# A change to a kernel

A Trainium2 kernel in raw Bass. Each change is traced through the code before it is run; then its result is given, and at the end why.

## The kernel

This version passes the check below. Parts that the changes do not touch are left out, as marked.

~~~python
from contextlib import ExitStack
import concourse.bass as bass
import numpy as np
from concourse import mybir
F32 = mybir.dt.float32
F32R = mybir.dt.float32r
BF16 = mybir.dt.bfloat16
ALU = mybir.AluOpType
ACT = mybir.ActivationFunctionType
AX_X = mybir.AxisListType.X
P = 128
BANK = 512
KIB = 1024
# ... lines 14 to 16 left out
    def take(self, name, shape, dt=F32):
        size = int(np.prod(shape[1:])) * mybir.dt.size(dt)
        size = -(-size // 32) * 32
        assert self.at + size <= self.end, (name, self.at, size, self.end)
        t = self.nc.alloc_sbuf_tensor_at(name, shape, dt, offset=self.at)
        self.at += size
        return t
# ... lines 24 to 27 left out
def low_part(dve, lo, src, hi):
    return dve.tensor_tensor(lo, src, hi.bitcast(F32), ALU.subtract)
def perceiver_block(nc, x, ctx, ctxT, wq, wk, wkT, wv, wo, gq, gk, w_attn, b_qk, b_v, w_proj, b_proj,
                    wguT, wpT, out):
    B, TQ, DM = x.shape
    TK, CD = ctx.shape[1], ctx.shape[2]
    HD = gq.shape[0]
    H = wq.shape[1] // HD
# ... lines 36 to 38 left out
    KC = CD // P
    HQ = H * TQ
    GH = BANK // HD
    NG = H // GH
    TT = -(-TK // P)
# ... lines 44 to 52 left out
    assert HD == P and HQ == 2 * BANK and NT == BANK and DM == BANK and KC == 2 and MT == 4 and NG == 4
    with ExitStack() as whole:
        def sem(name):
            return whole.enter_context(nc.semaphore(name))
        ps = whole.enter_context(nc.psum_tensor("ps", [P, 8 * BANK], F32))
        def bank(i, n=1):
            return ps[:, i * BANK:(i + n) * BANK]
        qk_dram = nc.dram_tensor("qk_scratch", [B, P, KC * HQ], F32, kind="Internal").ap()
# ... lines 61 to 67 stand in the diff
        resid = lasting.take("resid", [P, MT, DM])
        gain = lasting.take("gain", [P, 1])
# ... lines 70 to 73 left out
        h_rstd = lasting.take("h_rstd", [P, MT])
        keys = Region(nc, lasting_end, keys_end)
# ... lines 76 to 83 stand in the diff
        k_log = keys.take("k_log", [P, H])
# ... lines 85 to 91 stand in the diff
        q_n = work.take("q_n", [P, 2, BANK])
        wq_raw = work.take("wq_raw", [P, 2, KD, BANK])
# ... lines 94 to 99 left out
        q_sq = work.take("q_sq", [P, 2, BANK])
        q_rstd = work.take("q_rstd", [P, MT * NG, GH])
# ... lines 102 to 108 stand in the diff
        first_row = [sum(rows[:t]) for t in range(TT)]
        assert rows[0] == rows[1] and 3 * P // 4 < rows[0] <= P
# ... lines 111 to 119 stand in the diff
        w_q = work.take("w_q", [P, BANK], BF16)
        w_out = work.take("w_out", [P, BANK], BF16)
# ... lines 122 to 125 left out
        ring = work.take("ring", [P, RING, HQ])
        p_hi = work.take("p_hi", [P, 2, HQ], F32R)
        p_lo = work.take("p_lo", [P, 2, HQ], F32R)
        col_max = work.take("col_max", [P, HQ])
        run_sum = work.take("run_sum", [P, HQ])
        col_sum = work.take("col_sum", [P, HQ])
        recip = work.take("recip", [P, HQ])
        pc_out = work.take("pc_out", [P, KC, HQ])
        NH3 = 3
        over = Region(nc, lasting_end, keys_end)
        wv_raw = over.take("wv_raw", [P, 2, KC, BANK])
        wo_raw = over.take("wo_raw", [P, 2, GH, DM])
        pc_raw0 = over.take("pc_raw0", [P, B, KC, GH * TQ])
        pc_raw1 = over.take("pc_raw1", [P, B, KC, GH * TQ])
        pc_raw = (pc_raw0, pc_raw1)
        value_work = Region(nc, keys_end, top)
# ... lines 142 to 156 left out
        work = Region(nc, keys_end, attn_end)
# ... lines 158 to 181 left out
        work = Region(nc, keys_end, top)
# ... lines 183 to 192 left out
        y_out = nc.alloc_sbuf_tensor_at("y_out", [P, MT, DM], F32, offset=keys_end)
# ... lines 194 to 206 left out
        pieces = []
        for j in range(NJ):
            for k in range(4):
                pieces.append((wgu_v[:, k, j * BANK:(j + 1) * BANK], tern_dram[:, 3 * j, k]))
            for k in range(4):
                pieces.append((wgu_v[:, k, FF + j * BANK:FF + (j + 1) * BANK], tern_dram[:, 3 * j + 1, k]))
# ... lines 213 to 221 stand in the diff
        x_in = [sem(f"x_in{m}") for m in range(MT)]
        gq_in, gk_in, gain_done = sem("gq_in"), sem("gk_in"), sem("gain_done")
# ... lines 224 to 234 left out
        fold_mm, fold_dve, fold_act, fold_kept = sem("fold_mm"), sem("fold_dve"), sem("fold_act"), sem("fold_kept")
        fold_out = [sem(f"fold_out{c}") for c in range(KC)]
        cT_in = [sem(f"cT_in{i}") for i in range(3)]
        cn_in = [sem(f"cn_in{i}") for i in range(3)]
        fq_in = sem("fq_in")
        cT_hi_done, cT_lo_done = sem("cT_hi_done"), sem("cT_lo_done")
        cn_hi_done, cn_lo_done = sem("cn_hi_done"), sem("cn_lo_done")
        fq_hi_done, fq_lo_done = sem("fq_hi_done"), sem("fq_lo_done")
        keys_mm, k_squared, k_summed, k_var = sem("keys_mm"), sem("k_squared"), sem("k_summed"), sem("k_var")
        k_guessed, k_refined = sem("k_guessed"), sem("k_refined")
        scores_mm, scaled, maxed, max_spread = sem("scores_mm"), sem("scaled"), sem("maxed"), sem("max_spread")
        shifted, exped, p_hi_done, p_lo_done = sem("shifted"), sem("exped"), sem("p_hi_done"), sem("p_lo_done")
        summed, sum_spread, sum_guessed, sum_refined = (
# ... lines 248 to 254 stand in the diff
        wo_in = [sem(f"wo_in{i}") for i in range(2)]
        wv_hi_done, wv_lo_done, wo_hi_done, wo_lo_done = (
# ... lines 257 to 321 left out
        width = GH * TQ
        def pe_program(pe):
            for m in range(MT):
                if m == 0:
                    pe.wait_ge(consts, 3)
# ... lines 327 to 333 left out
            def fold(g, c):
# ... lines 335 to 338 left out
                half = slice(c * P, (c + 1) * P)
# ... lines 340 to 344 left out
            for n in range(NQT + 3):
                g, m = divmod(n, MT)
                if n < NQT:
                    cols = slice(m * P, (m + 1) * P)
# ... lines 349 to 354 left out
                    for k in range(KD):
                        if m == 0:
                            pe.wait_ge(wq_lo_done, KD * g + k + 1)
                        done = products(pe, bank(Q_BANKS[n % 3]), xT_hi[:, k, cols], xT_lo[:, k, cols],
# ... lines 359 to 368 left out
                    t.then_inc(q_turned, 1)
                if MT + 2 <= n < NQT + 2 and n % MT in (2, 3):
# ... lines 371 to 377 stand in the diff
                    pe.wait_ge(wk_lo_done, KC * NG)
                pe.wait_ge(*free[kb])
                for k in range(KC):
                    done = products(pe, bank(kb), cT_hi[:, i, k], cT_lo[:, i, k],
                                    wk_hi[:, k, cols], wk_lo[:, k, cols], k == 0, k == KC - 1)
                done.then_inc(keys_mm, 1)
                free[kb] = (k_squared, NG * s + g + 1)
            def ternary_groups(i):
                pe.wait_ge(consts, 6)
                pe.wait_ge(w_abs_sgn, 2 * i + 1)
                pe.wait_ge(*free[0])
                pe.matmul(bank(0), group_ones[:], w_abs[:], start=True, stop=True).then_inc(w_groups, 1)
# ... lines 390 to 396 stand in the diff
                    if s > 0:
# ... lines 398 to 404 stand in the diff
                b, t, n = tiles[v]
                if c2 == 0:
                    pe.wait_ge(p_lo_done, v + 1)
                    pe.wait_ge(cn_lo_done, v + 1)
                if t == 0 and b > 0:
                    pe.wait_ge(evacuated, evacuations(b - 1, c2) if b - 1 < B - 2 else evacuations(b - 1))
                cc = slice(c2 * P, (c2 + 1) * P)
                for half in range(2):
                    hh = slice(half * BANK, (half + 1) * BANK)
                    done = products(pe, bank(AV_BANK + c2 * 2 + half), cn_hi[0:n, v % 2, cc], cn_lo[0:n, v % 2, cc],
                                    p_hi[0:n, v % 2, hh], p_lo[0:n, v % 2, hh], t == 0, t == TT - 1)
                done.then_inc(av_mm, 1)
            for s in range(N + LAG_AV):
                v = s - LAG_AV
                for g in range(NG):
                    if s < N:
                        key_bank(s, g)
                    if g < 2 and 1 < s <= N:
                        scores(s - 1, g)
                    if g == 3 and s in piece_at:
                        ternary_groups(piece_at[s])
# ... lines 426 to 433 left out
            for head in range(H + 1):
# ... lines 435 to 451 left out
                if heads == [0]:
                    pe.wait_ge(evacuated, evacuations(B - 1))
                for m in range(MT if heads else 0):
                    cols = slice(m * P, (m + 1) * P)
# ... lines 456 to 490 left out
            def values(m):
                bk = 6 + m % 2
                cols = slice(m * P, (m + 1) * P)
# ... lines 494 to 545 left out
            def output(m):
                cols = slice(m * P, (m + 1) * P)
# ... lines 548 to 619 left out
            def down(f):
# ... lines 621 to 623 left out
                for m in range(MT):
                    cols = slice(m * P, (m + 1) * P)
# ... lines 626 to 650 left out
        def dve_program(dve):
# ... lines 652 to 663 left out
            def low_turned(m, bk, hi, lo, r):
                cols = slice(m * P, (m + 1) * P)
# ... lines 666 to 671 left out
            def low_wkT(g, c):
                half = slice(c * P, (c + 1) * P)
                dve.wait_ge(wkT_hi_done, KC * g + c + 1)
                low_part(dve, wkT_lo[:, :, half], wkT_raw[:, g % 2, :, half],
                         wkT_hi[:, :, half]).then_inc(wkT_lo_done, 1)
            def low_wk(i):
                k, cols = i // NG, slice(i % NG * BANK, (i % NG + 1) * BANK)
                dve.wait_ge(wk_hi_done, i + 1)
                low_part(dve, wk_lo[:, k, cols], wk_raw[:, i % 2], wk_hi[:, k, cols]).then_inc(wk_lo_done, 1)
            def fold_copy(g, c):
                dve.wait_ge(fold_mm, GH * (KC * g + c) + 1)
                if g > 0:
                    dve.wait_ge(fold_out[c], 16 * g)
                    dve.wait_ge(fold_kept, KC * (g - 1) + c + 1)
                j = GH * (KC * g + c)
                dve.tensor_copy(folded[:, c, :, 0, :], bank(F_BANKS[j % 3]).rearrange(
                    "p (b q) -> p b q", b=B)).then_inc(fold_dve, 1)
# ... lines 689 to 706 left out
            for n in range(NQT + 3):
                g, m = divmod(n, MT)
                if n >= 3:
# ... lines 710 to 712 left out
                    cols = slice(mi * P, (mi + 1) * P)
# ... lines 714 to 741 left out
                if n % 2 and wk_pieces < KC * NG:
                    low_wk(wk_pieces)
                    wk_pieces += 1
            def ring_slot(s):
# ... lines 746 to 760 stand in the diff
                dve.tensor_reduce(k_sum[0:n, i, (NG - 1) * GH:], sq[0:n].rearrange("p (h d) -> p h d", h=GH),
                                  AX_X, ALU.add).then_inc(k_summed, 1)
# ... lines 763 to 776 left out
            def scale_scores(s):
                n = tiles[s][2]
                dve.wait_ge(scores_mm, s + 1)
                dve.wait_ge(k_refined, 3 * (s + 1))
                if s >= RING:
                    dve.wait_ge(p_lo_done, s - RING + 1)
                    dve.wait_ge(summed, sum_count(s - RING))
# ... lines 784 to 787 left out
            def track_max(s):
# ... lines 789 to 792 left out
                if t == 1:
                    if b == 0:
                        dve.wait_ge(consts, 8)
                    else:
                        dve.wait_ge(max_spread, b)
                    dve.tensor_tensor(run_max[0:n], ring_slot(s - 1), ring_slot(s), ALU.max).then_inc(maxed, 1)
                else:
                    dve.wait_ge(maxed, max_count(s - 1))
                    dve.tensor_tensor(run_max[0:n], run_max[0:n], ring_slot(s), ALU.max).then_inc(maxed, 1)
            def subtract_max(u):
                b, t, n = tiles[u]
                if t == 0:
                    dve.wait_ge(max_spread, b + 1)
                    dve.wait_ge(maxed, max_count(b * TT + TT - 1))
                dve.tensor_tensor(ring_slot(u), ring_slot(u), col_max[0:n], ALU.subtract).then_inc(shifted, 1)
            def numerator_lo(u):
                n = tiles[u][2]
                dve.wait_ge(p_hi_done, u + 1)
                low_part(dve, p_lo[0:n, u % 2], ring_slot(u), p_hi[0:n, u % 2]).then_inc(p_lo_done, 1)
            def track_sum(u):
# ... lines 813 to 816 left out
                if t == 1:
                    if b == 0:
                        dve.wait_ge(consts, 9)
# ... lines 820 to 825 left out
            def sum_refine(b):
                dve.wait_ge(sum_guessed, 2 * (b + 1))
                dve.wait_ge(pc_stored, 16 * b)
                dve.tensor_tensor(pc_out[:, 0], col_sum[:], recip[:], ALU.mult).then_inc(sum_refined, 1)
                dve.wait_ge(sum_refined, 2 * b + 1)
                dve.scalar_tensor_tensor(out=recip[:], in0=pc_out[:, 0], scalar=2.0, in1=recip[:],
                                         op0=ALU.subtract, op1=ALU.mult, reverse0=True).then_inc(sum_refined, 1)
                dve.wait_ge(sum_refined, 2 * b + 2)
            def evacuate(b):
                if b < B - 2:
                    for c2 in range(KC):
                        dve.wait_ge(av_mm, KC * b * TT + KC * (TT - 1) + c2 + 1)
                        dve.tensor_tensor(pc_out[:, c2], bank(AV_BANK + 2 * c2, 2), recip[:],
                                          ALU.mult).then_inc(evacuated, 1)
                else:
                    dve.wait_ge(av_mm, KC * TT * (b + 1))
                    for g in range(NG):
                        cols = slice(g * width, (g + 1) * width)
                        to = slice((g - 2) * width, (g - 1) * width) if b == B - 1 else cols
                        dst = pc_raw[g][:, b] if g < 2 else pc_out[:, :, to]
                        dve.tensor_tensor(
                            dst, bank(AV_BANK, 4).rearrange("p (c n) -> p c n", c=KC)[:, :, cols],
                            recip[:, cols].unsqueeze(1).broadcast_to([P, KC, width]), ALU.mult).then_inc(evacuated, 1)
            def ternary_round(i):
                first = 5 * i
                dve.wait_ge(w_mean, i + 1)
                dve.tensor_scalar(w_scale[:], w_scale[:], 1e-8, None, ALU.max).then_inc(w_steps, 1)
                dve.wait_ge(w_steps, first + 1)
                if i > 0:
                    dve.wait_ge(w_out_done, i)
                dve.scalar_tensor_tensor(out=w_q[:], in0=w_scale[:], scalar=257.0 / 512.0, in1=w_abs[:],
                                         op0=ALU.mult, op1=ALU.is_lt).then_inc(w_steps, 1)
                dve.wait_ge(w_steps, first + 2)
                dve.tensor_tensor(w_q[:], w_q[:], w_scale[:], ALU.mult).then_inc(w_steps, 1)
                dve.wait_ge(w_steps, first + 3)
                dve.tensor_tensor(w_q[:], w_q[:], w_abs[:], ALU.subtract).then_inc(w_steps, 1)
                dve.wait_ge(w_steps, first + 4)
                dve.tensor_tensor(w_q[:], w_q[:], w_abs[:], ALU.add).then_inc(w_steps, 1)
                dve.wait_ge(w_steps, first + 5)
                dve.wait_ge(w_abs_sgn, 2 * (i + 1))
                if i > 0:
                    dve.wait_ge(w_stored, 16 * i)
                dve.tensor_tensor(w_out[:], w_q[:], w_sgn[:], ALU.mult).then_inc(w_out_done, 1)
            def low_head_weights(head):
                g, h, i = head // GH, head % GH, head % NH3
                dve.wait_ge(wv_hi_done, head + 1)
                low_part(dve, wv_lo[:, i], wv_raw[:, g % 2, :, h * HD:(h + 1) * HD], wv_hi[:, i]).then_inc(wv_lo_done, 1)
# ... lines 873 to 894 stand in the diff
                    track_sum(u)
# ... lines 896 to 911 stand in the diff
            def low_pc(head):
                g, h, i = head // GH, head % GH, head % NH3
                qs = slice(h * TQ, (h + 1) * TQ)
                for k in range(KC):
                    dve.wait_ge(pc_hi_done, KC * head + k + 1)
                    low_part(dve, pc_lo[:, i, k], pc_raw[g % 2][:, :, k, qs], pc_hi[:, i, k]).then_inc(pc_lo_done, 1)
            def low_wa(n, k):
                i = [(0, 0), (1, 0), (0, 1), (1, 1), (0, 2), (1, 2), (0, 3), (1, 3)].index((n, k)) \
# ... lines 920 to 925 stand in the diff
            for head in range(H):
                dve.wait_ge(oT_hi_done, head + 1)
                low_part(dve, oT_lo[:, head % 2], bank(head % 2), oT_hi[:, head % 2]).then_inc(oT_lo_done, 1)
# ... lines 929 to 977 left out
            def causal_probs(m):
# ... lines 979 to 984 left out
                if m == 0:
                    dve.wait_ge(consts, 12)
# ... lines 987 to 1030 left out
            for m in range(MT):
# ... lines 1032 to 1036 left out
                cols = slice(m * P, (m + 1) * P)
# ... lines 1038 to 1074 left out
        def act_program(act):
            act.preload_act_table_set("natural_log_exp_and_others")
            def high_turned(m, bk, hi, r):
                act.wait_ge(ln_turned, r * MT + m + 1)
                act.copy(hi[:, :, m * P:(m + 1) * P], bank(bk).rearrange("p (k t) -> p k t", k=KD)).then_inc(ln_hi, 1)
            def high_wq(g, k):
# ... lines 1081 to 1084 left out
                act.copy(wq_hi[:, g % 2, k], wq_raw[:, g % 2, k]).then_inc(wq_hi_done, 1)
            def high_wkT(g, c):
                half = slice(c * P, (c + 1) * P)
# ... lines 1088 to 1091 left out
                act.copy(wkT_hi[:, :, half], wkT_raw[:, g % 2, :, half]).then_inc(wkT_hi_done, 1)
            def high_wk(i):
                k, cols = i // NG, slice(i % NG * BANK, (i % NG + 1) * BANK)
                act.wait_ge(wk_in[i % 2], 16 * (i // 2 + 1))
                act.copy(wk_hi[:, k, cols], wk_raw[:, i % 2]).then_inc(wk_hi_done, 1)
            def fold_copies(g, c):
                if g > 0:
                    act.wait_ge(fold_out[c], 16 * g)
                    act.wait_ge(fold_kept, KC * (g - 1) + c + 1)
                for h in range(1, GH):
                    j = GH * (KC * g + c) + h
                    act.wait_ge(fold_mm, j + 1)
                    act.copy(folded[:, c, :, h, :], bank(F_BANKS[j % 3]).rearrange(
                        "p (b q) -> p b q", b=B)).then_inc(fold_act, 1)
                act.wait_ge(fold_dve, KC * g + c + 1)
                act.wait_ge(fold_act, 3 * (KC * g + c + 1))
                first = c * HQ + g * GH * TQ
                act.dma_start(qk_dram[1:B, :, first:first + GH * TQ].rearrange("b p n -> p b n"),
                              folded[:, c, 1:B].rearrange("p b h q -> p b (h q)")).then_inc(fold_out[c], 16)
# ... lines 1111 to 1117 left out
            for n in range(NQT + 3):
# ... lines 1119 to 1130 left out
                if g + 1 < NG:
# ... lines 1132 to 1143 left out
                if n % 2 and wk_pieces < KC * NG:
                    high_wk(wk_pieces)
                    wk_pieces += 1
            def ring_slot(s):
# ... lines 1148 to 1170 stand in the diff
                if g == NG - 1:
                    if s > 0:
# ... lines 1173 to 1189 left out
            def exponential(u):
                act.wait_ge(shifted, u + 1)
                act.activation(ring_slot(u), ring_slot(u), ACT.Exp).then_inc(exped, 1)
            def numerator_hi(u):
# ... lines 1194 to 1196 left out
                act.copy(p_hi[0:tiles[u][2], u % 2], ring_slot(u)).then_inc(p_hi_done, 1)
            def sum_log(b):
                act.wait_ge(sum_spread, b + 1)
                if b > 0:
                    act.wait_ge(evacuated, evacuations(b - 1))
                act.activation(recip[:], col_sum[:], ACT.Ln).then_inc(sum_guessed, 1)
            def sum_guess(b):
# ... lines 1204 to 1216 stand in the diff
                if head >= NH3:
                    act.wait_ge(value_mm, head - NH3 + 1)
                act.copy(wv_hi[:, i], wv_raw[:, g % 2, :, h * HD:(h + 1) * HD]).then_inc(wv_hi_done, 1)
                act.wait_ge(wo_in[g % 2], 16 * (g // 2 + 1))
                if head >= NH3:
# ... lines 1222 to 1244 stand in the diff
                    numerator_hi(u)
                if key:
                    key_square(s, 3)
                if s in piece_at:
                    i = piece_at[s]
                    act.wait_ge(w_groups, i + 1)
                    act.activation(w_scale[:], bank(0), ACT.Copy, scale=1.0 / GROUP).then_inc(w_mean, 1)
                if num:
                    high_cn(u)
# ... lines 1254 to 1264 stand in the diff
            def high_pc(head):
                g, h, i = head // GH, head % GH, head % NH3
                qs = slice(h * TQ, (h + 1) * TQ)
# ... lines 1268 to 1270 left out
                if head in (0, GH):
                    act.wait_ge(evacuated, evacuations(B - 1, g))
                if head >= NH3:
                    act.wait_ge(value_mm, head - NH3 + 1)
                for k in range(KC):
                    act.copy(pc_hi[:, i, k], pc_raw[g % 2][:, :, k, qs]).then_inc(pc_hi_done, 1)
            def high_wa(n, k):
                if k == 0:
                    act.wait_ge(wa_in[n], 16)
                act.copy(wa_hi[:, n % 2, k], wa_raw[n][:, k]).then_inc(wa_hi_done, 1)
            act.wait_ge(p_lo_done, N)
            high_pc(0)
            high_pc(1)
            for head in range(H):
# ... lines 1285 to 1287 left out
                act.copy(oT_hi[:, head % 2], bank(head % 2)).then_inc(oT_hi_done, 1)
# ... lines 1289 to 1298 left out
            def widen(blk, k):
                if blk == 0:
                    act.wait_ge(w_bf_in, 16)
                act.copy(wt[:, blk, k], w_bf[:, blk, k]).then_inc(wide_act, 1)
# ... lines 1303 to 1314 left out
            for m in range(MT):
                for g in range(4):
# ... lines 1317 to 1319 left out
                    act.copy(pT[:, g], bank(4 + g % 2)).then_inc(pT_copied, 1)
# ... lines 1321 to 1325 left out
                act.copy(aT_hi[:, :, m * P:(m + 1) * P], bank(6).rearrange("p (k t) -> p k t", k=KD)).then_inc(
# ... lines 1327 to 1339 left out
            for f in range(FT):
# ... lines 1341 to 1348 left out
                act.copy(hT_hi[:, i], hT[:, i]).then_inc(h_hi_done, 1)
# ... lines 1350 to 1355 left out
        def pool_program(pool):
            pool.memset(ident[:], 0.0).then_inc(consts, 1)
            pool.memset(neg_half[:], -0.5).then_inc(consts, 1)
            pool.wait_ge(consts, 1)
            pool.affine_select(out=ident[:], in_=ident[:], compare_op=ALU.not_equal, fill=1.0, base=0,
                               pattern=[[-1, P]], channel_multiplier=1).then_inc(consts, 1)
            pool.memset(group_ones[:], 0.0).then_inc(consts, 1)
            pool.wait_ge(consts, 4)
            for g in range(P // GROUP):
                gs = slice(g * GROUP, (g + 1) * GROUP)
# ... lines 1366 to 1383 stand in the diff
                if n < NQT:
                    pool.wait_ge(q_var, n + 1)
                    pool.tensor_tensor(q_rstd[:, n], q_rstd[:, n], neg_half[:, 0:GH], ALU.pow).then_inc(q_rstd_done, 1)
                if MT + 2 <= n < NQT + 2 and n % MT in (2, 3):
                    keep_first(n // MT - 1, n % MT - 2)
# ... lines 1389 to 1398 stand in the diff
                    if b > 0:
# ... lines 1400 to 1412 stand in the diff
            pool.memset(mask[:], 0.0).then_inc(consts, 1)
            pool.memset(mask_b[:], 0.0).then_inc(consts, 1)
            pool.memset(p_diag[:], 0.0).then_inc(consts, 1)
            pool.wait_ge(consts, 11)
            pool.affine_select(out=mask[:], in_=mask[:], compare_op=ALU.is_ge, fill=NEG, base=0,
                               pattern=[[-1, TQ]], channel_multiplier=1).then_inc(consts, 1)
            pool.affine_select(out=mask_b[:], in_=mask_b[:], compare_op=ALU.is_ge, fill=NEG, base=-TQ,
                               pattern=[[-1, TQ]], channel_multiplier=1).then_inc(consts, 1)
            for m in range(MT):
                inverse_root(m, 1)
            def diagonal_low(m):
                i, hp = m % 2, slice(TQ, P)
                pool.wait_ge(causal_rec, m + 1)
                if m == 0:
                    pool.wait_ge(biased, MT)
                    pool.wait_ge(consts, 12)
# ... lines 1429 to 1469 left out
        def sp_program(sp):
# ... lines 1471 to 1478 left out
            def load_wk(i):
                if i >= 2:
                    sp.wait_ge(wk_lo_done, i - 1)
                sp.dma_start(wk_raw[:, i % 2], wk_v[:, i // NG, i % NG * BANK:(i % NG + 1) * BANK]).then_inc(
# ... lines 1483 to 1495 left out
            for n in range(NQT + 3):
                g, m = divmod(n, MT)
                if m == MT - 1 and g + 2 < NG:
# ... lines 1499 to 1501 left out
                if n % 2 and n // 2 + 2 < KC * NG:
                    load_wk(n // 2 + 2)
            def load_cT(s):
                b, t, n = tiles[s]
                if s >= 3:
                    sp.wait_ge(cT_lo_done, s - 2)
                n = min(P, TK - first_row[t])
                sp.dma_start(cT_raw[:, s % 3, :, 0:n], cT_v[b, :, :, first_row[t]:first_row[t] + n]).then_inc(
                    cT_in[s % 3], 16)
            def load_cn(s):
                b, t, n = tiles[s]
# ... lines 1513 to 1525 stand in the diff
                    sp.wait_ge(wo_lo_done, GH * (g - 1))
                sp.dma_start(wv_raw[:, g % 2], wv_v[:, :, g * BANK:(g + 1) * BANK]).then_inc(wv_in[g % 2], 16)
                sp.dma_start(wo_raw[:, g % 2], wo_v[:, g * GH:(g + 1) * GH, :]).then_inc(wo_in[g % 2], 16)
            def load_pc(g, b0, b1):
                for c2 in range(KC):
                    first = c2 * HQ + g * width
                    sp.dma_start(pc_raw[g % 2][:, b0:b1, c2, :],
                                 pc_dram[b0:b1, :, first:first + width].rearrange("b p n -> p b n")).then_inc(
                                     pc_in[2 * (g % 2) + c2], 16)
            def store_context(b):
                sp.wait_ge(evacuated, evacuations(b))
                dst = pc_dram[b].rearrange("p (k n) -> p k n", k=KC)
                if b < B - 2:
                    sp.dma_start(dst, pc_out[:]).then_inc(pc_stored, 16)
                elif b == B - 2:
                    sp.dma_start(dst[:, :, 2 * width:], pc_out[:, :, 2 * width:]).then_inc(pc_stored, 16)
                else:
                    sp.dma_start(dst[:, :, 2 * width:], pc_out[:, :, 0:2 * width]).then_inc(pc_stored, 16)
# ... lines 1544 to 1546 left out
            for s in range(N + LAG_AV):
                u, v = s - LAG_P, s - LAG_AV
                if s + 3 < N:
                    load_cT(s + 3)
                if 0 <= u + 2 < N:
# ... lines 1552 to 1566 stand in the diff
                    sp.wait_ge(scores_mm, N)
                    sp.wait_ge(max_spread, B)
                    sp.wait_ge(w_stored, 16 * NP)
                    load_v_weights(0)
                    load_v_weights(1)
                if s == N + 1:
# ... lines 1573 to 1582 stand in the diff
            sp.dma_start(bias_qk[:], b_qk).then_inc(bias_in[0], 16)
            sp.dma_start(bias_v[:], b_v.partition_broadcast(P)).then_inc(bias_in[1], 16)
            sp.dma_start(bias_o[:], b_proj.partition_broadcast(P)).then_inc(bias_in[2], 16)
            store_context(B - 1)
            for head in range(H):
                if head in (1, GH + 1):
# ... lines 1589 to 1591 left out
                    sp.wait_ge(pc_stored, 16 * B)
                    load_pc(g + 2, 0, B)
# ... lines 1594 to 1647 left out
~~~

## The check

Each version is built for the chip and then run in the instruction-level simulator with its race detector on. The run must end, and the outputs must be finite and agree with the reference within bounds. A version can fail by a data race, a semaphore race, a deadlock, NaN or inf, wrong values, a read of memory that it has not written, or a refusal by the build. The simulator fills memory that was never written with NaN and refuses most reads of bytes that still belong to an earlier tile.

## Change 1, to the kernel above

~~~diff
--- before.py
+++ after.py
@@ -61,7 +61,8 @@
         pc_dram = nc.dram_tensor("pc_scratch", [B, P, KC * HQ], F32, kind="Internal").ap()
         tern_dram = nc.dram_tensor("ternary_scratch", [P, 3 * NJ, 4, BANK], BF16, kind="Internal").ap()
         base = -(-nc.sbuf_base // 32) * 32
-        lasting_end, keys_end, top = base + 10 * KIB, base + 66 * KIB, nc.sbuf_top // 32 * 32
+        lasting_end = base + 9 * KIB + 256
+        keys_end, top = lasting_end + 56 * KIB, nc.sbuf_top // 32 * 32
         lasting = Region(nc, base, lasting_end)
         ident = lasting.take("ident", [P, P])
         neg_half = lasting.take("neg_half", [P, 16])
@@ -76,8 +77,8 @@
         wk_hi = keys.take("wk_hi", [P, KC, H * HD], F32R)
         wk_lo = keys.take("wk_lo", [P, KC, H * HD], F32R)
         cT_raw = keys.take("cT_raw", [P, 3, KC, P])
-        cT_hi = keys.take("cT_hi", [P, 3, KC, P], F32R)
-        cT_lo = keys.take("cT_lo", [P, 3, KC, P], F32R)
+        cT_hi = keys.take("cT_hi", [P, 4, KC, P], F32R)
+        cT_lo = keys.take("cT_lo", [P, 4, KC, P], F32R)
         sq = keys.take("sq", [P, BANK])
         k_sum = keys.take("k_sum", [P, 2, H])
         k_mean = keys.take("k_mean", [P, 2, H])
@@ -85,7 +86,7 @@
         k_step = keys.take("k_step", [P, H])
         k_rstd = keys.take("k_rstd", [P, 2, H])
         run_max = keys.take("run_max", [P, HQ])
-        fq_raw = keys.take("fq_raw", [P, KC, HQ])
+        fq_raw = keys.take("fq_raw", [P, HQ])
         work = Region(nc, keys_end, top)
         xT_hi = work.take("xT_hi", [P, KD, NT], F32R)
         xT_lo = work.take("xT_lo", [P, KD, NT], F32R)
@@ -102,7 +103,7 @@
         qT_hi = work.take("qT_hi", [P, 2, GH, NT], F32R)
         qT_lo = work.take("qT_lo", [P, 2, GH, NT], F32R)
         folded = work.take("folded", [P, KC, B, GH, TQ])
-        RING = 15
+        RING = 14
         LAG_P = TT + 1
         LAG_AV = TT + 2
         rows = [TK // TT + (t < TK % TT) for t in range(TT)]
@@ -111,9 +112,9 @@
         tiles = [(b, t, rows[t]) for b in range(B) for t in range(TT)]
         N = len(tiles)
         work = Region(nc, keys_end, top)
-        fq_hi = work.take("fq_hi", [P, KC, HQ], F32R)
-        fq_lo = work.take("fq_lo", [P, KC, HQ], F32R)
-        w_raw = work.take("w_raw", [P, 2, BANK])
+        fq_hi = work.take("fq_hi", [P, 2, KC, HQ], F32R)
+        fq_lo = work.take("fq_lo", [P, 2, KC, HQ], F32R)
+        w_raw = work.take("w_raw", [P, BANK])
         w_abs = work.take("w_abs", [P, BANK], BF16)
         w_sgn = work.take("w_sgn", [P, BANK], BF16)
         w_scale = work.take("w_scale", [P, BANK], BF16)
@@ -213,9 +214,10 @@
             for k in range(4):
                 pieces.append((wp_v[:, 4 * j + k, :], tern_dram[:, 3 * j + 2, k]))
         NP = len(pieces)
-        piece_slots = list(range(2, LAG_AV))
-        later = NP - len(piece_slots)
-        piece_slots += [LAG_AV + (2 * i + 1) * (N - LAG_AV) // (2 * later) for i in range(later)]
+        FQ_STEPS = (4, 7)
+        piece_slots = list(range(2, TT + 1))
+        piece_slots += [b * TT + t for b in range(1, B) for t in (3, 5, 8, 10, 12)]
+        piece_slots = sorted(piece_slots + [(B - 1) * TT + 6])
         piece_at = {s: i for i, s in enumerate(piece_slots)}
         assert len(piece_at) == NP and max(piece_at) < N
         consts = sem("consts")
@@ -248,7 +250,7 @@
             sem("summed"), sem("sum_spread"), sem("sum_guessed"), sem("sum_refined"))
         av_mm, evacuated, pc_stored = sem("av_mm"), sem("evacuated"), sem("pc_stored")
         w_in, w_abs_sgn, w_groups, w_mean = (
-            [sem(f"w_in{i}") for i in range(2)], sem("w_abs_sgn"), sem("w_groups"), sem("w_mean"))
+            sem("w_in"), sem("w_abs_sgn"), sem("w_groups"), sem("w_mean"))
         w_steps, w_out_done, w_stored = sem("w_steps"), sem("w_out_done"), sem("w_stored")
         pc_in = [sem(f"pc_in{i}") for i in range(4)]
         wv_in = [sem(f"wv_in{i}") for i in range(2)]
@@ -371,7 +373,7 @@
                     fold(n // MT - 1, n % MT - 2)
             free = {0: (q_normed, 14), 1: (q_normed, 15)}
             def key_bank(s, g):
-                kb, cols, i = g % 2, slice(g * BANK, (g + 1) * BANK), s % 3
+                kb, cols, i = g % 2, slice(g * BANK, (g + 1) * BANK), s % 4
                 if g == 0:
                     pe.wait_ge(cT_lo_done, s + 1)
                 if s == 0 and g == 0:
@@ -390,7 +392,7 @@
                 free[0] = (w_mean, i + 1)
             def scores(s, half):
                 b, t, n = tiles[s]
-                i, hh = s % 3, slice(half * BANK, (half + 1) * BANK)
+                i, hh = s % 4, slice(half * BANK, (half + 1) * BANK)
                 if half == 0:
                     if t == 0:
                         pe.wait_ge(fq_lo_done, KC * (b + 1))
@@ -398,7 +400,7 @@
                         pe.wait_ge(scaled, s)
                 for k in range(KC):
                     done = products(pe, bank(S_BANK + half), cT_hi[:, i, k], cT_lo[:, i, k],
-                                    fq_hi[:, k, hh], fq_lo[:, k, hh], k == 0, k == KC - 1)
+                                    fq_hi[:, b % 2, k, hh], fq_lo[:, b % 2, k, hh], k == 0, k == KC - 1)
                 if half == 1:
                     done.then_inc(scores_mm, 1)
             def weighted_context(v, c2):
@@ -746,15 +748,15 @@
                 return ring[0:tiles[s][2], s % RING]
             def low_cT(s):
                 dve.wait_ge(cT_hi_done, s + 1)
-                low_part(dve, cT_lo[:, s % 3], cT_raw[:, s % 3], cT_hi[:, s % 3]).then_inc(cT_lo_done, 1)
+                low_part(dve, cT_lo[:, s % 4], cT_raw[:, s % 3], cT_hi[:, s % 4]).then_inc(cT_lo_done, 1)
             def low_cn(s):
                 n = tiles[s][2]
                 dve.wait_ge(cn_hi_done, s + 1)
                 low_part(dve, cn_lo[0:n, s % 2], cn_raw[0:n, s % 3], cn_hi[0:n, s % 2]).then_inc(cn_lo_done, 1)
-            def low_fq(b):
-                for k in range(KC):
-                    dve.wait_ge(fq_hi_done, KC * b + k + 1)
-                    low_part(dve, fq_lo[:, k], fq_raw[:, k], fq_hi[:, k]).then_inc(fq_lo_done, 1)
+            def low_fq(b, k):
+                raw = run_max if b == 0 and k == 1 else fq_raw
+                dve.wait_ge(fq_hi_done, KC * b + k + 1)
+                low_part(dve, fq_lo[:, b % 2, k], raw[:], fq_hi[:, b % 2, k]).then_inc(fq_lo_done, 1)
             def key_mean(s):
                 i, n = s % 2, tiles[s][2]
                 dve.wait_ge(k_squared, NG * (s + 1))
@@ -873,22 +875,25 @@
                 dve.wait_ge(wo_hi_done, head + 1)
                 low_part(dve, wo_lo[:, i], wo_raw[:, g % 2, h], wo_hi[:, i]).then_inc(wo_lo_done, 1)
             low_cT(0)
+            low_cT(1)
             for s in range(N + LAG_AV):
                 u, v = s - LAG_P, s - LAG_AV
                 scored, num, av = 0 <= s - 1 < N, 0 <= u < N, 0 <= v < N
                 if s == 0:
                     for c in range(KC):
                         fold_copy(NG - 1, c)
-                    low_fq(0)
+                    for k in range(KC):
+                        low_fq(0, k)
                 if num and tiles[u][1] > 0:
                     subtract_max(u)
-                if av and v > 0 and tiles[v][1] == 0:
-                    evacuate(tiles[v][0] - 1)
                 if av:
                     numerator_lo(v)
                     low_cn(v)
                 if num and tiles[u][1] == 0:
                     subtract_max(u)
+                if v > 0 and tiles[v][1] == 0:
+                    sum_refine(tiles[v][0] - 1)
+                    evacuate(tiles[v][0] - 1)
                 if scored:
                     key_refine(s - 1)
                 if num:
@@ -896,16 +901,16 @@
                 if scored:
                     scale_scores(s - 1)
                     track_max(s - 1)
-                if s > 1 and s < N and tiles[s][1] == 0:
-                    low_fq(tiles[s][0])
-                if s + 1 < N:
-                    low_cT(s + 1)
+                if s + 2 < N and tiles[s][1] > 0:
+                    low_cT(s + 2)
+                if s < N and tiles[s][0] + 1 < B and tiles[s][1] in FQ_STEPS:
+                    low_fq(tiles[s][0] + 1, FQ_STEPS.index(tiles[s][1]))
                 if s in piece_at:
                     ternary_round(piece_at[s])
-                if av and tiles[v][1] == TT - 1:
-                    sum_refine(tiles[v][0])
                 if s < N:
                     key_mean(s)
+                if s + 2 < N and tiles[s][1] == 0:
+                    low_cT(s + 2)
                 if s == N + 3:
                     for head in range(NH3):
                         low_head_weights(head)
@@ -920,6 +925,7 @@
                     if n < 2 else n * KD + k
                 dve.wait_ge(wa_hi_done, i + 1)
                 low_part(dve, wa_lo[:, n % 2, k], wa_raw[n][:, k], wa_hi[:, n % 2, k]).then_inc(wa_lo_done, 1)
+            sum_refine(B - 1)
             evacuate(B - 1)
             low_pc(0)
             low_pc(1)
@@ -1148,23 +1154,24 @@
                 return ring[0:tiles[s][2], s % RING]
             def high_cT(s):
                 act.wait_ge(cT_in[s % 3], 16 * (s // 3 + 1))
-                if s >= 3:
-                    act.wait_ge(scores_mm, s - 2)
-                act.copy(cT_hi[:, s % 3], cT_raw[:, s % 3]).then_inc(cT_hi_done, 1)
+                if s >= 4:
+                    act.wait_ge(scores_mm, s - 3)
+                act.copy(cT_hi[:, s % 4], cT_raw[:, s % 3]).then_inc(cT_hi_done, 1)
             def high_cn(s):
                 n = tiles[s][2]
                 act.wait_ge(cn_in[s % 3], 16 * (s // 3 + 1))
                 if s >= 2:
                     act.wait_ge(av_mm, KC * (s - 1))
                 act.copy(cn_hi[0:n, s % 2], cn_raw[0:n, s % 3]).then_inc(cn_hi_done, 1)
-            def high_fq(b):
+            def high_fq(b, k):
+                raw = run_max if b == 0 and k == 1 else fq_raw
                 if b == 0:
                     act.wait_ge(fold_kept, KC * NG)
                 else:
-                    act.wait_ge(fq_in, 16 * b)
-                    act.wait_ge(scores_mm, TT * b)
-                for k in range(KC):
-                    act.copy(fq_hi[:, k], fq_raw[:, k]).then_inc(fq_hi_done, 1)
+                    act.wait_ge(fq_in, 16 * (KC * (b - 1) + k + 1))
+                if b >= 2:
+                    act.wait_ge(scores_mm, TT * (b - 1))
+                act.copy(fq_hi[:, b % 2, k], raw[:]).then_inc(fq_hi_done, 1)
             def key_square(s, g):
                 i, n = s % 2, tiles[s][2]
                 act.wait_ge(keys_mm, NG * s + g + 1)
@@ -1204,13 +1211,13 @@
                 act.wait_ge(sum_guessed, 2 * b + 1)
                 act.activation(recip[:], recip[:], ACT.Exp, scale=-1.0).then_inc(sum_guessed, 1)
             def ternary_abs(i):
-                act.wait_ge(w_in[i % 2], 16 * (i // 2 + 1))
+                act.wait_ge(w_in, 16 * (i + 1))
                 if i > 0:
                     act.wait_ge(w_steps, 5 * i)
                     act.wait_ge(w_groups, i)
                     act.wait_ge(w_out_done, i)
-                act.activation(w_abs[:], w_raw[:, i % 2], ACT.Abs).then_inc(w_abs_sgn, 1)
-                act.activation(w_sgn[:], w_raw[:, i % 2], ACT.Sign).then_inc(w_abs_sgn, 1)
+                act.activation(w_abs[:], w_raw[:], ACT.Abs).then_inc(w_abs_sgn, 1)
+                act.activation(w_sgn[:], w_raw[:], ACT.Sign).then_inc(w_abs_sgn, 1)
             def high_head_weights(head):
                 g, h, i = head // GH, head % GH, head % NH3
                 act.wait_ge(wv_in[g % 2], 16 * (g // 2 + 1))
@@ -1222,23 +1229,27 @@
                     act.wait_ge(wo_mm, head - NH3 + 1)
                 act.copy(wo_hi[:, i], wo_raw[:, g % 2, h]).then_inc(wo_hi_done, 1)
             high_cT(0)
+            high_cT(1)
             for s in range(N + LAG_AV):
                 u, v = s - LAG_P, s - LAG_AV
                 key, num = s < N, 0 <= u < N
+                ends = v >= 0 and tiles[v][1] == TT - 1
                 if key:
                     key_square(s, 0)
-                if num:
+                if num and tiles[u][1] > 0:
                     exponential(u)
                 if key:
                     key_square(s, 1)
-                if s + 1 < N:
-                    high_cT(s + 1)
-                if s > 1 and s < N and tiles[s][1] == 0:
-                    high_fq(tiles[s][0])
+                if s + 2 < N:
+                    high_cT(s + 2)
+                if num and tiles[u][1] == 0:
+                    exponential(u)
                 if s in piece_at:
                     ternary_abs(piece_at[s])
-                if v >= 0 and tiles[v][1] == TT - 1:
-                    sum_guess(tiles[v][0])
+                if ends:
+                    sum_log(tiles[v][0])
+                if key and tiles[s][0] + 1 < B and tiles[s][1] in FQ_STEPS:
+                    high_fq(tiles[s][0] + 1, FQ_STEPS.index(tiles[s][1]))
                 if key:
                     key_square(s, 2)
                 if num:
@@ -1254,11 +1265,12 @@
                 if s == 0:
                     for c in range(KC):
                         fold_copies(NG - 1, c)
-                    high_fq(0)
+                    for k in range(KC):
+                        high_fq(0, k)
                 if key:
                     key_guess(s)
-                if num and tiles[u][1] == TT - 1:
-                    sum_log(tiles[u][0])
+                if ends:
+                    sum_guess(tiles[v][0])
                 if s == N + 2:
                     for head in range(NH3):
                         high_head_weights(head)
@@ -1366,18 +1378,17 @@
                 pool.memset(group_ones[gs, gs], 1.0).then_inc(consts, 1)
             pool.wait_ge(consts, 6)
             pool.memset(ones_col[:], 1.0).then_inc(consts, 1)
-            pool.wait_ge(consts, 7)
-            pool.memset(run_max[P // 2:], -3.0e38).then_inc(consts, 1)
             def inverse_root(m, r):
                 pool.wait_ge(ln_stat, 3 * (r * MT + m + 1))
                 pool.tensor_tensor(stat[:, m, 7:8], stat[:, m, 7:8], neg_half[:, 0:1], ALU.pow).then_inc(ln_rstd, 1)
             def keep_first(g, c):
                 pool.wait_ge(fold_dve, KC * g + c + 1)
                 pool.wait_ge(fold_act, 3 * (KC * g + c + 1))
+                first = (fq_raw, run_max)[c]
                 pool.tensor_scalar(
-                    fq_raw[:, c, g * width:(g + 1) * width], folded[:, c, 0].rearrange("p h q -> p (h q)"), 1.0, 0.0,
+                    first[:, g * width:(g + 1) * width], folded[:, c, 0].rearrange("p h q -> p (h q)"), 1.0, 0.0,
                     ALU.mult, ALU.add).then_inc(fold_kept, 1)
-            pool.wait_ge(consts, 8)
+            pool.wait_ge(consts, 7)
             for m in range(MT):
                 inverse_root(m, 0)
             for n in range(NQT + 3):
@@ -1389,10 +1400,20 @@
             for c in range(KC):
                 keep_first(NG - 1, c)
             pool.wait_ge(fold_kept, KC * NG)
+            pool.wait_ge(fq_lo_done, KC)
+            pool.memset(run_max[P // 2:], -3.0e38).then_inc(consts, 1)
+            pool.wait_ge(consts, 8)
             pool.memset(run_sum[P // 2:], 0.0).then_inc(consts, 1)
             pool.wait_ge(consts, 9)
             for s in range(N + LAG_AV):
                 u = s - LAG_P
+                if 0 <= s - 1 < N and tiles[s - 1][1] == TT - 1:
+                    b = tiles[s - 1][0]
+                    pool.wait_ge(maxed, (TT - 1) * (b + 1))
+                    if b > 0:
+                        pool.wait_ge(shifted, b * TT)
+                    pool.partition_all_reduce(col_max[:], run_max[:], P,
+                                              bass.bass_isa.ReduceOp.max).then_inc(max_spread, 1)
                 if 0 <= u < N and tiles[u][1] == TT - 1:
                     b = tiles[u][0]
                     pool.wait_ge(summed, (TT - 1) * (b + 1))
@@ -1400,13 +1421,6 @@
                         pool.wait_ge(sum_refined, 2 * b)
                     pool.partition_all_reduce(col_sum[:], run_sum[:], P,
                                               bass.bass_isa.ReduceOp.add).then_inc(sum_spread, 1)
-                if 0 <= s - 1 < N and tiles[s - 1][1] == TT - 1:
-                    b = tiles[s - 1][0]
-                    pool.wait_ge(maxed, (TT - 1) * (b + 1))
-                    if b > 0:
-                        pool.wait_ge(shifted, b * TT)
-                    pool.partition_all_reduce(col_max[:], run_max[:], P,
-                                              bass.bass_isa.ReduceOp.max).then_inc(max_spread, 1)
             NEG = -1.0e30
             pool.wait_ge(av_mm, KC * N)
             pool.wait_ge(evacuated, evacuations(B - 1))
@@ -1513,13 +1527,13 @@
                 if s >= 3:
                     sp.wait_ge(cn_lo_done, s - 2)
                 sp.dma_start(cn_raw[0:n, s % 3, :], ctx[b, first_row[t]:first_row[t] + n, :]).then_inc(cn_in[s % 3], 16)
-            def load_fq(b):
-                sp.wait_ge(fq_lo_done, KC * b)
-                sp.dma_start(fq_raw[:], qk_dram[b].rearrange("p (k n) -> p k n", k=KC)).then_inc(fq_in, 16)
+            def load_fq(b, k):
+                sp.wait_ge(fq_lo_done, KC * b + k)
+                sp.dma_start(fq_raw[:], qk_dram[b][:, k * HQ:(k + 1) * HQ]).then_inc(fq_in, 16)
             def load_piece(i):
-                if i > 1:
-                    sp.wait_ge(w_abs_sgn, 2 * (i - 1))
-                sp.dma_start(w_raw[:, i % 2], pieces[i][0]).then_inc(w_in[i % 2], 16)
+                if i > 0:
+                    sp.wait_ge(w_abs_sgn, 2 * i)
+                sp.dma_start(w_raw[:], pieces[i][0]).then_inc(w_in, 16)
             def load_v_weights(g):
                 if g >= 2:
                     sp.wait_ge(wv_lo_done, GH * (g - 1))
@@ -1552,15 +1566,12 @@
                     if u + 2 == 0:
                         sp.wait_ge(fold_mm, GH * KC * NG)
                     load_cn(u + 2)
-                if s in piece_at and piece_at[s] + 2 < NP:
-                    load_piece(piece_at[s] + 2)
                 if s == 1:
                     sp.wait_ge(fold_out[0], 16 * NG)
                     sp.wait_ge(fold_out[1], 16 * NG)
-                    load_fq(1)
                     sp.wait_ge(fold_kept, KC * NG)
+                    load_fq(1, 0)
                     load_piece(0)
-                    load_piece(1)
                 if v > 0 and tiles[v][1] == 0:
                     store_context(tiles[v][0] - 1)
                 if s == N:
@@ -1573,10 +1584,14 @@
                     sp.wait_ge(pc_stored, 16 * (B - 2))
                     for g in range(2):
                         load_pc(g, 0, B - 2)
-                if s + 1 < N and tiles[s + 1][1] == 0 and tiles[s + 1][0] + 1 < B:
-                    load_fq(tiles[s + 1][0] + 1)
+                if s < N and tiles[s][1] == FQ_STEPS[0] and tiles[s][0] + 1 < B:
+                    load_fq(tiles[s][0] + 1, 1)
+                if s < N and tiles[s][1] == FQ_STEPS[1] and tiles[s][0] + 2 < B:
+                    load_fq(tiles[s][0] + 2, 0)
                 if s in piece_at:
                     i = piece_at[s]
+                    if i + 1 < NP:
+                        load_piece(i + 1)
                     sp.wait_ge(w_out_done, i + 1)
                     sp.dma_start(pieces[i][1], w_out[:]).then_inc(w_stored, 16)
             sp.wait_ge(evacuated, evacuations(B - 1))
~~~

### Trace

1. The diff, in order.
 - Region bounds: `lasting_end` becomes base + 9472, and `keys_end` is 57344 above it.
 - `cT_hi`/`cT_lo` go from 3 to 4 slots. `fq_raw` is halved.
 - `RING` 15 → 14. `fq_hi`/`fq_lo` are doubled. `w_raw` is single.
 - Piece slots are rescheduled and `FQ_STEPS` is added. `w_in` becomes one semaphore.
 - PE: `s % 4` and `b % 2` indices.
 - DVE: `low_cT` two ahead, `low_fq(b, k)`, `sum_refine` moved next to `evacuate`.
 - ACT: matching `high_cT`, `high_fq`, `ternary_abs`, `sum_log`/`sum_guess` moves.
 - Pool: batch 0's second fq half goes into `run_max`. The `run_max` memset moves later, and the max reduce comes before the sum reduce.
 - SP: `load_fq(b, k)`, `load_piece` one ahead.

2. Constants. H = 16, TQ = 64, HQ = 1024, B = 8, KC = 2 and KD = 4 follow from the assertion. Slots number (TT-1) + 35 + 1 = TT + 35, and NP = 12·NJ. TT = 13 gives 48 with NJ = 4, and t = 12 is then a real tile. Extra slot 97 is not among 94, 96, 99, 101, 103. The maximum is 103 < N = 104. No duplicate slots.

3. Keys bytes: wk 32768, cT_raw 3072, cT_hi/lo 8192, sq 2048, `run_max` and `fq_raw` 8192, and under 1 KiB of statistics. That is about 55 KB of 57344. The `over` region is 8192 + 16384 + 16384 + 16384 = 57344, an exact fit.

4. cT slots. Does `high_cT(s+2)` overwrite slot (s-2)%4 too early? It waits `scores_mm, (s+2)-3` = s-1, so scores(s-2) is done. `low_cT` waits `cT_hi_done`, so `cT_lo` inherits this. PE `key_bank(1)` needs `cT_lo_done` 2, given before the loop. At s=0 `low_cT(2)` follows `key_mean(0)`, whose `k_squared` 4 needs only `key_bank(0)`. `load_cT(3)` waits `cT_lo_done` 1. Closed.

5. Ring of 14. At loop step s, `scale_scores(s-1)` reuses the slot of tile s-15 = v. It waits `p_lo_done` v+1, and `numerator_lo(v)` stands earlier in the step. When v has t=0, its last sum read is `track_sum(v+1)` = `track_sum(u)`, also above `scale_scores`. At s=26: v=11, u=12, slot 25%14 = 11. Holds.

6. fq stream.
 - `load_fq(1,0)` waits `fq_lo_done` 2. `load_fq(1,1)` at s=4 waits 3, met by `low_fq(1,0)` at s=4. `load_fq(2,0)` at s=7 waits 4.
 - `high_fq(2,0)` at s=17 waits `fq_in` 48 and `scores_mm` 13, so slot 0 is free.
 - The last, `high_fq(7,1)`, waits 16·14. There are 14 loads.
 
 No cycle appears.

7. `run_max` as fq storage. Pool writes all 1024 columns over g = 0..3. ACT waits `fold_kept` 8, DVE waits `fq_hi_done` 2. The memset waits `fq_lo_done` 2, and `track_max(1)` waits `consts` 8. No reader is overtaken.

8. Sum path. Pool at s=13b+13 reduces max(b), then sum(b-1). Max needs `track_max(13b+12)` and `shifted` 13b, both in DVE step 13b+13. `sum_log(b-1)` and `sum_guess(b-1)` run in ACT step 13b+14, and `sum_refine(b-1)` in DVE step 13b+15, before `evacuate`. The last runs after the loop, with ACT's guess at step 118. Piece loads count `w_in` 16(i+1), one in flight at a time. All close.

9. What do the moved work buffers now lie on? Prologue layout, bytes from `keys_end`: xT_hi 8192, xT_lo 16384, q_n 20480, wq_raw 36864. Lines 94 to 99 are left out. The uses of the unseen names (`wq_hi[:, g % 2, k]`, wq_lo alike, `wkT_raw[:, g % 2, :, half]`, `wkT_hi[:, :, half]`, wkT_lo, `wk_raw[:, i % 2]`) give six buffers: 16384, 16384, 8192, 4096, 4096, 4096, reaching 90112. Then q_sq 94208, q_rstd 94464, qT_hi 110848, qT_lo 127232, and `folded` is 127232..143616.

10. Attention layout after the change: fq_hi/lo 32768, w_raw 34816, five bf16 buffers 39936, cn_raw 3·1024 → 43008, cn_hi/lo → 47104 (sizes from their use; one further left-out line could only add). Then ring 14·4096 → 104448, p_hi 112640, p_lo 120832, col_max 124928, `run_sum` 124928..129024. The end is 145408, and 145408 + 66816 = 212224. Against 208 KiB = 212992, that leaves 768 for base and any unseen buffer, consistent with the trimmed lasting region. Before the change `run_sum` was 114688..118784, wholly below `folded`. Now it covers `folded` from 127232 to 129024.

11. Who still uses those bytes? `folded[:, 0, 0]` is 127232..128256 and `folded[:, 0, 1]` starts at 128256. The final ACT DMA for c=0 reads `folded[:, c, 1:B]` and signals `fold_out[0]` at 64. The first 768 bytes of b=1 are under `run_sum`, in partitions 64..127 too, which `pool.memset(run_sum[P // 2:], 0.0)` writes.

12. Is that memset behind the DMA? Its waits are `fold_kept` 8, `fq_lo_done` 2 and `consts` 8.
 - `fold_kept` follows `fold_dve`/`fold_act`, the copies into `folded`, not its store.
 - `fq_lo_done` follows `fq_hi_done`, and `high_fq(0, k)` waits only `fold_kept`.
 - ACT issues the DMA earlier in its stream, but the Trainium skill's DMA page says only the full completion count shows that a transfer has finished. Issue order does not.
 - `fold_copies(3, 1)` waits `fold_out[1]` 48, not `fold_out[0]` 64.
 - Only SP waits `fold_out[0], 16 * NG`, and nothing from SP after it reaches Pool before the memset.
 
 The read by the store and the write by Pool are unordered.

13. Other overlaps: col_sum, recip and pc_out also lie on `folded`, but are first written around step 26 and later, behind `fq_in`-fed scores of batch 1, which follow SP's wait. The first fq_hi/fq_lo writes fall on finished xT, q_n and wq_raw. Only `run_sum` is early enough to collide.

14. Weighing: the slot, fq and sum protocols hold. The enlarged fq buffers shift `run_sum` 10240 bytes up onto `folded`, whose last store has no completion wait before the memset. This is a missing ordering on every schedule, met right at the start of the attention loop. If the store loses in time, context scores of batch 1 would also be damaged, but the race should be reported first. The remaining doubt is the left-out buffer shapes. A data race is forecast.

Verdict before the run: it fails with a data race (chance of passing: 13 in 100).

### Result

The version failed with a data race.

~~~text
RaceCondition: Single-core race (core 0)
WRITE(run_sum_101) without proper synchronization with prior op READ(folded_85) that updates fold_out0 to 64, but this WRITE only waited on fold_out0 >= 48. The prior op is SDMA packets on HWDGE queue of Activation (qActDynamicHW) engines 0,1,2,3,4,5,6,7,8,9,10,11,12,13,14,15 (#6 on engine 0).
Prior Instruction I-12969 : ACT DMACopy wait:S[fold_act]>=21 out=[dt.float32@qk_scratch_set+262912:[[2048, 128], [262144, 7], [1, 256]]] in=[dt.float32@folded_85_set+256:[[4096, 128], [256, 7], [1, 256]]] queue=qActDynamicHW mode=Copy oob_is_err=True cce_op=AluOpType.bypass single_packet=False ant_dge_precooked=True  update:S[fold_out0]+=16
Current Instruction I-17562 :  PL Memset wait:S[consts]>=8 out=[dt.float32@run_sum_101_set+65536:[[1024, 64], [1, 1024]]] mode=Const constant=0  update:S[consts]++1
~~~

## Trying a fix

Steps 10 to 12 found this. `run_sum_101` is the memset target, and `folded_85` is read by the store that raises `fold_out0` to 64. Pool inherits only 48, from the earlier fold copies. A repair must give Pool the full count, `16 * NG`, before the `run_sum` memset.

~~~diff
--- before.py
+++ after.py
@@ -1404,4 +1404,5 @@
             pool.memset(run_max[P // 2:], -3.0e38).then_inc(consts, 1)
             pool.wait_ge(consts, 8)
+            pool.wait_ge(fold_out[0], 16 * NG)
             pool.memset(run_sum[P // 2:], 0.0).then_inc(consts, 1)
             pool.wait_ge(consts, 9)
~~~

The memset now follows the last c=0 store. The c=1 half of `folded` starts at byte 135424, beyond the end of `run_sum` at 129024, so `fold_out[1]` is not needed. ACT issues the store after `fold_kept` inputs that Pool does not hold back, and `fold_out[0]` gets exactly four increments, so no cycle or count problem arises. No bytes are added. Left-out buffer shapes or a later fault hidden by this early stop remain the risk, which is modest. Chance of passing: 87 in 100.

The patched version passed the check.

The run confirms the ordering in the simulator; the patched version was not run on a chip. The wait cures the fault and gives up the overlap of the store with the memset. "Must give Pool the full count" is too strong: moving `run_sum` off `folded` would also do. The store does wait on Pool, for `fold_kept` 5, but that comes before the memset. Byte 135424 rests on left-out takes.

## Why change 1 failed

The rule is the Trainium skill's DMA page: only the full completion count shows that a transfer has finished, so neither its issue nor the copies that fed it free the bytes it reads.

In the passing kernel the address protected these lines: by the same sizes `run_sum` ended at 118784, below `folded`. On a chip nothing orders them either, so zeros could reach batch 1 of `qk_dram` in partitions 64 to 127. How often that happens was not run.

The trace in hindsight. The forecast was right, by the true cause. Steps 9 to 12 decided it: the layout sums, the 768 shared bytes, and the missing wait for `fold_out[0]` at 64. The recount agrees: 143616 is the end of `folded`, 145408 the end of the attention buffers, and the shift is 16384 - 2048 - 4096 = 10240. Steps 9 and 10 rested on left-out takes sized from their use; the message confirms the overlap and the 4096-element (16 KiB) row of `folded`, though not the offsets. B = 8 is confirmed by the seven batches stored. The open doubt over unseen shapes did not matter, and the patched version's pass supports the slot, fq and sum counts in the simulator.

To carry over. When enlarged or shrunk buffers move later ones in a reused region, recompute which old buffer each now covers, and check that its first writer is ordered, by its own wait or through another engine's, after every access of the old buffer there. For a DMA whose old buffer a compute instruction overwrites, as here, that means after the DMA is complete, which its full completion count shows, not just after the copies that fed it.
